# A change to a kernel

A Trainium2 kernel in raw Bass. Each change is traced through the code before it is run; then its result is given, and at the end why.

## The inputs

From the reference program:

~~~python
kernel_name = 'mk_audio_tower_d2_tok_audfeat1024_r4_a8d014'
~~~

The reference program's inputs, by name, type and shape:

~~~text
x: float32 [64, 32, 125]
L0_tok_W: float32 [256, 512]
L0_attn_W_qkv: float32 [256, 4096]
L0_attn_W_out: float32 [2048, 256]
L0_ffn_router_w: float32 [256, 8]
L0_ffn_w1: float32 [8, 256, 704]
L0_ffn_v1: float32 [8, 256, 704]
L0_ffn_w2: float32 [8, 704, 256]
L0_ffn_bias: float32 [256]
L1_attn_w_attn: float32 [256, 768]
L1_attn_b_attn: float32 [768]
L1_attn_la_attn: float32 [256, 16]
L1_attn_lb_attn: float32 [16, 768]
L1_attn_w_proj: float32 [256, 256]
L1_attn_b_proj: float32 [256]
L1_attn_la_proj: float32 [256, 16]
L1_attn_lb_proj: float32 [16, 256]
L1_attn_kv_scale: float32 []
L1_attn_kv_zero_point: float32 []
L1_ffn_W1: float32 [1024, 256]
L1_ffn_b1: float32 [1024]
L1_ffn_W2: float32 [256, 1024]
L1_ffn_b2: float32 [256]
~~~

## The kernel

This version passes the check below. Parts that the changes do not touch are left out, as marked.

~~~python
from contextlib import ExitStack
import concourse.bass as bass
from concourse import mybir
F32 = mybir.dt.float32
BF16 = mybir.dt.bfloat16
I32 = mybir.dt.int32
U32 = mybir.dt.uint32
ALU = mybir.AluOpType
ACT = mybir.ActivationFunctionType
AX = mybir.AxisListType
RMAX = bass.bass_isa.ReduceOp.max
P = 128
B, S, D = 64, 15, 256
T = B * S
NC = 2
TC = T // NC
GRP = 4 * S
NG = T // GRP
GC = NG // NC
GP = 64
NT = T // 120
DK = D // P
KT_TOK = 512 // P
NPAIR = 8
HD0 = 64
NE, F = 8, 704
WE_COLS = DK * 2 * F + 6 * D
W2_AT = DK * 2 * F
EPS = 1e-5
MAGIC = 1.5 * 2.0 ** 23
TOPK = 2
NH1, HD1 = 16, 16
NU = NT // 2
LORA, LORA_SCALE = 16, 2.0
H1 = 1024
HM = H1 // P
NSLOT = (TOPK * T) // P + NE - 1
FH = F // 2
TT = 120
LOGITS_LESS, CHOSEN = 2, 12
def build(nc, a, out):
    ctx = ExitStack()
    with ctx:
        def sb(name, shape, dt=F32):
            return ctx.enter_context(nc.sbuf_tensor(name, shape, dt))
        def sem(name):
            return ctx.enter_context(nc.semaphore(name))
        ps = ctx.enter_context(nc.psum_tensor("ps", [P, 8, 512], F32))
        h = sb("h", [P, DK, T])
        hn_flat = sb("hn", [P, DK * NG * GP])
        hn = hn_flat[:, :].rearrange("p (k g t) -> p k g t", k=DK, g=NG)
        hn_dense = hn_flat[:, 0:DK * T].rearrange("p (k t) -> p k t", k=DK)
        ident = sb("ident", [P, P])
        mean_w = sb("mean_w", [P, P])
# ... lines 55 to 59 left out
        def cut(n0, n):
            return arena[:, n0:n0 + n]
        QT_AT, KT_AT, PT_AT, V_AT, OT_AT, S_AT = 0, 1920, 2880, 3840, 5888, 7808
        MASK_AT, WQKV_AT, WOUT_AT = 9856, 10816, 11840
# ... lines 64 to 78 left out
        hs = nc.dram_tensor("hs", (T, D), F32, kind="Internal").ap()
        ys = nc.dram_tensor("ys", (TOPK * T + NSLOT * P, D), F32, kind="Internal").ap()
# ... lines 81 to 89 left out
        def small(n0, n, rows=TT):
            return arena[0:rows, 6528 + n0:6528 + n0 + n]
# ... lines 92 to 117 left out
        ROUTE_COLS = TT + 2 * NE * NE + NSLOT + TOPK * NT + P
        route_const = cut(7808, ROUTE_COLS)[0:TT]
        dump_row = cut(7808 + ROUTE_COLS, NSLOT)
        before = route_const[:, 0:TT]
# ... lines 122 to 136 left out
        def lay(n0, n):
            return wide[:, n0:n0 + n]
# ... lines 139 to 150 left out
        w_up_q = lay(32256, 1024).bitcast(BF16).rearrange("p (k n) -> p k n", k=DK)
        w_down_q = lay(33280, 1024).bitcast(BF16).rearrange("p (k n) -> p k n", k=HM)
        stat1 = cut(3840, 384).rearrange("p (u s n) -> p u s n", u=NU, s=3)
        b_q = lay(34304, 2)
        q_stat = lay(34496, 64)
        b_v = lay(0, 256)
        inv_scale = lay(256, 1)
        hid1 = lay(4096, 7680).rearrange("p (m t) -> p m t", m=HM)
        x_q = lay(11904, 960).bitcast(BF16).rearrange("p (k t) -> p k t", k=DK)
        hid_q = lay(12864, 3840).bitcast(BF16).rearrange("p (m t) -> p m t", m=HM)
        x_m = lay(18048, 1920).rearrange("p (k t) -> p k t", k=DK)
        out_sb = lay(20000, 1920).rearrange("p (k t) -> p k t", k=DK)
# ... lines 163 to 170 left out
        ln_var, ln_sd_set, ln_rs_set, hn_set = sem("ln_var"), sem("ln_sd_set"), sem("ln_rs_set"), sem("hn_set")
# ... lines 172 to 182 left out
        turned_to_slots, rows_in_set, rows_out_set, experts_set = (
            sem("turned_to_slots"), sem("rows_in_set"), sem("rows_out_set"), sem("experts_set"))
# ... lines 185 to 204 left out
        up1_done, hid1_set = sem("up1_done"), sem("hid1_set")
        hid_range, hid_all, hid_step, hid_rounded, hid_q_set = (
            sem("hid_range"), sem("hid_all"), sem("hid_step"), sem("hid_rounded"), sem("hid_q_set"))
        down1_done, h_biased, final = sem("down1_done"), sem("h_biased"), sem("final")
        y_mixed, y_turned, h_moe = sem("y_mixed"), sem("y_turned"), sem("h_moe")
        def less1(u):
            return (s1_less_pool, u) if u in (1, 2) else (s1_less, 1 if u == 0 else 2)
        def bank(b, n=TC):
            return ps[:, b, 0:n]
        def ln_pe(pe, l, c, wait_h):
            wait_h(pe, c)
            for k in range(DK):
                mm = pe.matmul(bank(4 + c), mean_w[:, :], h[:, k, c * TC:(c + 1) * TC],
                               start=(k == 0), stop=(k == DK - 1))
            mm.then_inc(ln_mean, 1)
        def ln_pe_var(pe, l, c):
            pe.wait_ge(ln_sq_set, 2 * l + c + 1)
            for t in range(4):
                for k in range(DK):
                    mm = pe.matmul(ps[0:TT, 6 + c, t:t + 1], ln_sq[:, c, k, t * TT:(t + 1) * TT], mean_w[:, 0:1],
                                   start=(k == 0), stop=(k == DK - 1))
            mm.then_inc(ln_var, 1)
        def keep_warm(pe, n, b=7):
            for _ in range(n):
                pe.matmul(bank(b, P), mean_w[:, :], mean_w[:, :], start=True, stop=True)
        def ln_pe_spread(pe, l, c):
            if l == 0 and c == 0:
                pe.wait_ge(ident_in, 16)
            pe.wait_ge(ln_rs_set, 2 * l + c + 1)
            for t in range(4):
                mm = pe.matmul(ps[:, 6 + c, t * TT:(t + 1) * TT], rstd[:, c, t:t + 1].broadcast_to([TT, P]),
                               ident[0:TT, 0:TT], start=True, stop=True)
            mm.then_inc(ln_spread, 1)
        def ln_dve_center(dve, l, c, wait_h):
            wait_h(dve, c)
            dve.wait_ge(ln_mean, 2 * l + c + 1)
            dve.tensor_tensor(ln_xc[:, c, :, :], h[:, :, c * TC:(c + 1) * TC],
                              bank(4 + c).unsqueeze(1).broadcast_to([P, DK, TC]), ALU.subtract).then_inc(ln_xc_set, 1)
        def ln_dve_invert(dve, l, c):
            dve.wait_ge(ln_sd_set, 2 * l + c + 1)
            dve.reciprocal(rstd[:, c, :], rstd[:, c, :]).then_inc(ln_rs_set, 1)
        def ln_dve_scale(dve, l, c):
            dve.wait_ge(ln_spread, 2 * l + c + 1)
            if l == 0 and c == 0:
                dve.wait_ge(hn_zeroed, 1)
            for k in range(DK):
                norm_out = (hn_dense[:, k, c * TC:(c + 1) * TC].rearrange("p (g t) -> p g t", g=GC) if l % 2
                            else hn[:, k, c * GC:(c + 1) * GC, 0:GRP])
                i = dve.tensor_tensor(norm_out,
                                      ln_xc[:, c, k, :].rearrange("p (g t) -> p g t", g=GC),
                                      bank(6 + c).rearrange("p (g t) -> p g t", g=GC), ALU.mult)
            i.then_inc(hn_set, 1)
        def ln_act_square(act, l, c):
            act.wait_ge(ln_xc_set, 2 * l + c + 1)
            act.activation(ln_sq[:, c, :, :], ln_xc[:, c, :, :], ACT.Square).then_inc(ln_sq_set, 1)
        def ln_act_sqrt(act, l, c):
            act.wait_ge(ln_var, 2 * l + c + 1)
            act.activation(rstd[:, c, :], ps[0:TT, 6 + c, 0:4], ACT.Sqrt, bias=eps[0:TT, 0:1]).then_inc(ln_sd_set, 1)
        def added(n, m):
            return DK * NC + DK * n + m + 1
        def h_after_tok(eng, c):
            eng.wait_ge(h_added, DK * (c + 1))
        def h_after_att0(eng, c):
            eng.wait_ge(h_added, added(2 * (NPAIR - 1) + c, DK - 1))
        def h_after_moe(eng, c):
            eng.wait_ge(h_moe, DK * (c + 1))
        def h_after_att1(eng, c):
            eng.wait_ge(h_att1, DK * (c + 1))
        tables = iter(range(12))
        def load_table(act, function):
            n = next(tables)
            act.activation(probe[:, n:n + 1], eps[0:1, :], function)
# ... lines 277 to 291 left out
            def next_out_weights(i):
                sp.wait_ge(wo_done, 4 * i)
                sp.dma_start(w_out, a["w_out"][i]).then_inc(wout_in, 16)
            def next_weights(i):
                sp.wait_ge(qk_done, 6 * i)
                sp.dma_start(w_qkv, a["w_qkv"][i]).then_inc(wqkv_in, 16)
# ... lines 298 to 335 left out
        def _(pe):
# ... lines 337 to 370 left out
            def scores(i, c, first):
                pe.wait_ge(qk_copied, 6 * i + 3 * c + 3)
                for b in range(2):
                    if not (first and c == 0):
                        pe.wait_ge(s_masked, 4 * i + 2 * c - 1 + b)
                    for g in range(4):
                        mm = pe.matmul(ps[0:2 * GRP, 2 + b, g * 120:(g + 1) * 120],
                                       qT[:, c * GC + 4 * b + g, :, :].rearrange("p h q -> p (h q)"),
                                       kB[:, 4 * b + g, :, :].rearrange("p r k -> p (r k)"), start=True, stop=True)
                    mm.then_inc(s_done, 1)
            def values(i):
                for vb in range(2):
                    pe.wait_ge(qk_copied, 6 * i + 2 + vb)
                    for t in range(4):
                        for k in range(DK):
                            mm = pe.matmul(ps[:, 1 - vb, t * P:(t + 1) * P],
                                           hn[:, k, 8 * vb + 2 * t:8 * vb + 2 * t + 2, :],
                                           w_qkv[:, k, 3 * P:4 * P], start=(k == 0), stop=(k == DK - 1))
                    mm.then_inc(v_done, 1)
            def turn_probs(n, c, first=False):
                pe.wait_ge(prob_set, n + 1)
                for b in range(2):
                    if not first:
                        pe.wait_ge(pt_copied, 2 * n - 1 + b)
                        pe.wait_ge(h_added, added(n - 2, b))
                    for g in range(4):
                        mm = pe.transpose(ps[:, 4 + b, g * 120:(g + 1) * 120],
                                          sc[0:120, c, 4 * b + g, :, :], ident[0:120, 0:120])
                    mm.then_inc(t_done, 1)
            def weigh_values(i, n, c, first=False):
                pe.wait_ge(v_copied[c], i + 1)
                for b in range(2):
                    pe.wait_ge(pt_copied, 2 * n + b + 1)
                    if not first:
                        pe.wait_ge(ot_copied, 2 * n - 1 + b)
                    for g in range(4):
                        mm = pe.matmul(ps[:, 6 + b, g * 120:(g + 1) * 120], vB[:, c * GC + 4 * b + g, :],
                                       pT[:, 4 * b + g, :], start=True, stop=True)
                    mm.then_inc(pv_done, 1)
            def project_out(i, n, c, last=False):
# ... lines 411 to 422 left out
            def pair(i, first=False):
# ... lines 424 to 440 left out
                weigh_values(i, 2 * i, 0, first)
            pair(0, first=True)
            with pe.Fori(1, NPAIR) as i:
                pair(i)
            turn_probs(2 * NPAIR - 1, 1)
            project_out(NPAIR - 1, 2 * NPAIR - 2, 0)
            weigh_values(NPAIR - 1, 2 * NPAIR - 1, 1)
            project_out(NPAIR - 1, 2 * NPAIR - 1, 1, last=True)
            for c in range(NC):
                ln_pe(pe, 1, c, h_after_att0)
# ... lines 451 to 456 left out
            for c in range(NC):
                pe.wait_ge(hn_set, 2 + c + 1)
                for t in range(4 * c, 4 * c + 4):
                    for k in range(DK):
                        mm = pe.matmul(ps[0:TT, 4, t * NE:(t + 1) * NE], hn_dense[:, k, t * TT:(t + 1) * TT],
                                       router[:, k, :], start=(k == 0), stop=(k == DK - 1))
                mm.then_inc(logits_done, 1)
            for t in range(NT):
                for k in range(DK):
                    mm = pe.transpose(ps[0:TT, t // 2, (t % 2) * D + k * P:(t % 2) * D + (k + 1) * P],
                                      hn_dense[:, k, t * TT:(t + 1) * TT], ident[:, :])
                if t % 2:
                    mm.then_inc(rows_turned, 1)
            pe.wait_ge(route_step, CHOSEN)
            pos = ps[0:TT, 5, 0:(NT + 1) * NE].rearrange("p (t e) -> p t e", e=NE)
            pe.matmul(pos, ones[:, :], chosen[:, NT, :].unsqueeze(1).broadcast_to([TT, NT + 1, NE]),
                      start=True, stop=False, skip_group_check=True)
            for t in range(NT):
                pe.matmul(pos[:, t + 1:NT + 1, :], ones[:, :],
                          chosen[:, t, :].unsqueeze(1).broadcast_to([TT, NT - t, NE]),
                          start=False, stop=False, skip_group_check=True)
            mm = pe.matmul(pos, before, chosen, start=False, stop=True, skip_group_check=True)
            mm.then_inc(count_done, 1)
            keep_warm(pe, 15)
# ... lines 481 to 488 left out
            def turn_rows(u, b):
                pe.wait_ge(x_loaded[b], 16 * u + 16)
                for k in range(DK):
                    mm = pe.transpose(ps[:, 7, k * P:(k + 1) * P], x_in_sb[:, b, k * P:(k + 1) * P], ident[:, :])
                mm.then_inc(x_turned, 1)
            def up(t, b, e, banks):
                for j in banks:
                    for k in range(DK):
                        mm = pe.matmul(bank(j, FH), x_T[:, b, k, :],
                                       experts[:, e, k * 2 * F + j * FH:k * 2 * F + (j + 1) * FH],
                                       start=(k == 0), stop=(k == DK - 1))
                    mm.then_inc(up_done, 1)
            def expert_at(t):
                return pe.value_load(expert_of[0:1, bass.ds(t, 1)], min_val=0, max_val=NE - 1)
            def turn_hidden(t, b, first=False):
                pe.wait_ge(hid_set, 2 * t + 2)
                if not first:
                    pe.wait_ge(hidT_a, t)
                    pe.wait_ge(hidT_b, t)
                for f in range(6):
                    n = min(P, F - f * P)
                    mm = pe.transpose(ps[0:n, 4 + f // 4, (f % 4) * P:(f % 4 + 1) * P],
                                      hid[:, b, f * P:f * P + n], ident[:, :])
                    if f in (3, 5):
                        mm.then_inc(hid_turned, 1)
            def down(t, b, first=False):
# ... lines 515 to 521 left out
                for f in range(6):
                    n = min(P, F - f * P)
                    mm = pe.matmul(bank(6, D), hid_T[0:n, b, f, :],
                                   experts[0:n, e, W2_AT + f * D:W2_AT + (f + 1) * D], start=(f == 0), stop=(f == 5))
# ... lines 526 to 552 left out
            for k in range(DK):
                for n in range(2):
                    pe.matmul(ps[:, 2 * k + n, 0:384], lora_att_a[:, k * P:(k + 1) * P],
                              lora_att_b[:, n * 384:(n + 1) * 384], start=True, stop=True)
                mm = pe.matmul(bank(4 + k, D), lora_proj_a[:, k * P:(k + 1) * P], lora_proj_b, start=True, stop=True)
            mm.then_inc(lora_done, 1)
            keep_warm(pe, 16)
# ... lines 560 to 575 left out
            def project_qk1(c):
                pe.wait_ge(hn_set, 4 + c + 1)
                for n in range(4):
                    if c == 1 and n >= 2:
                        pe.wait_ge(qk1_copied, 4 + n - 1)
                    for k in range(DK):
                        mm = pe.matmul(bank(n if c == 0 else 5 + 2 * (n % 2)), w_att[:, k, n * P:(n + 1) * P],
                                       hn[:, k, c * GC:(c + 1) * GC, 0:GRP], start=(k == 0), stop=(k == DK - 1))
                    mm.then_inc(proj1_done, 1)
            def values1(c):
                pe.wait_ge(hn_set, 4 + c + 1)
                for t in range(4 * c, 4 * c + 4):
                    if c == 1 and t % 2 == 0:
                        pe.wait_ge(v1_biased, t // 2 - 1)
                    for k in range(DK):
                        mm = pe.matmul(ps[:, 4 + 2 * (t // 2 % 2), (t % 2) * D:(t % 2 + 1) * D],
                                       hn[:, k, 2 * t:2 * t + 2, :], w_att[:, k, 2 * D:3 * D],
                                       start=(k == 0), stop=(k == DK - 1))
                    if t % 2:
                        mm.then_inc(v1_done, 1)
            def scores1(u):
# ... lines 597 to 602 left out
                for n in range(8):
                    al, f, half = n // 4, n // 2 % 2, n % 2
                    g = 4 * u + 2 * al + half
                    for j in range(4):
                        at = (al * 2 + f) * 2 * GRP
                        mm = pe.matmul(ps[64 * half:64 * half + 64, j, at:at + 2 * GRP].rearrange("p (r k) -> p r k", r=2),
                                       q1[32 * j:32 * j + 32, f, g, :],
                                       k1[32 * j:32 * j + 32, :, f, g * GRP:(g + 1) * GRP], start=True, stop=True)
                mm.then_inc(s1_done, 1)
            def attend1(u):
# ... lines 613 to 616 left out
                for n in range(4):
# ... lines 618 to 624 left out
                    mm.then_inc(t1_done, 1)
                pe.wait_ge(v1_copied, min(2, u // 2 + 1))
                pe.wait_ge(pt1_copied, 4 * u + 4)
                if u > 1:
                    pe.wait_ge(ot1_copied, u - 1)
                for f in range(DK):
                    for g in range(4):
                        for j in range(4):
                            mm = pe.matmul(ps[32 * j:32 * j + 32, 6 + u % 2, (4 * f + g) * GRP:(4 * f + g + 1) * GRP],
                                           v1B[:, 4 * u + g, 4 * f + j, :],
                                           pT1[:, u % 2, g // 2, 4 * f + j, (g % 2) * GP:(g % 2) * GP + GRP],
                                           start=True, stop=True)
                mm.then_inc(pv1_done, 1)
            project_qk1(0)
# ... lines 639 to 669 left out
            pe.wait_ge(w_q_set, 2)
            for n in range(NC * HM):
                c, m = n // HM, n % HM
                if m == 0:
                    pe.wait_ge(x_q_set, c + 1)
# ... lines 675 to 679 left out
                mm.then_inc(up1_done, 1)
            pe.wait_ge(hid1_set, HM * NC)
            for k in range(HM):
                pe.wait_ge(hid_q_set, k + 1)
                for c in range(NC):
                    for m in range(DK):
                        mm = pe.matmul(bank(2 * c + m), w_down_q[:, k, m * P:(m + 1) * P],
                                       hid_q[:, k, c * TC:(c + 1) * TC], start=(k == 0), stop=(k == HM - 1))
                        if k == HM - 1:
                            mm.then_inc(down1_done, 1)
        @block.scalar
        def _(act):
# ... lines 692 to 715 left out
            def copy_probs(n, first=False):
                for b in range(2):
                    act.wait_ge(t_done, 2 * n + b + 1)
                    if not first and b == 0:
                        act.wait_ge(pv_done, 2 * n)
                    act.activation(pT[:, 4 * b:4 * b + 4, :], bank(4 + b), ACT.Copy).then_inc(pt_copied, 1)
            def exps(i, c):
                act.wait_ge(s_less, 2 * i + c + 1)
                act.activation(sc[0:120, c, :, :, 0:GRP], sc[0:120, c, :, :, 0:GRP], ACT.Exp).then_inc(exp_done, 1)
# ... lines 725 to 737 left out
            def copy_out(n, c):
                for b in range(2):
                    act.wait_ge(pv_done, 2 * n + b + 1)
                    t0 = c * TC + b * 4 * GRP
                    act.activation(oT[:, :, t0:t0 + 4 * GRP].rearrange("p h (g q) -> p g h q", g=4),
                                   bank(6 + b).rearrange("p (g h q) -> p g h q", g=4, h=2),
                                   ACT.Copy).then_inc(ot_copied, 1)
            def pair(i, first=False):
# ... lines 746 to 758 left out
                copy_out(2 * i, 0)
            pair(0, first=True)
            with act.Fori(1, NPAIR) as i:
                pair(i)
# ... lines 763 to 776 left out
            def copy_x(t, b):
                act.wait_ge(x_turned, t + 1)
                act.activation(x_T[:, b, :, :], bank(7, D), ACT.Copy).then_inc(x_copied, 1)
            def expert_tile(t, b, at=2):
                for j in range(2):
                    act.wait_ge(up_done, 4 * t + j + 1)
                    act.activation(hid[:, b, j * FH:(j + 1) * FH], bank(j, FH), ACT.Gelu).then_inc(gelu_done, 1)
                if at > 0:
                    copy_hidden(t - 1, 1 - b)
                if at != 3:
                    copy_x(t + 1, 1 - b)
            def copy_hidden(t, b):
                act.wait_ge(hid_turned, 2 * t + 1)
                act.activation(hid_T[:, b, 0:4, :], ps[:, 4, :], ACT.Copy).then_inc(hidT_a, 1)
# ... lines 791 to 804 left out
            def copy_qk1(c):
                for n in range(4):
                    act.wait_ge(proj1_done, 4 * c + n + 1)
                    src = bank(n if c == 0 else 5 + 2 * (n % 2)).rearrange("p (g t) -> p g t", g=GC)
                    if n < 2:
                        act.activation(q1[:, n, c * GC:(c + 1) * GC, 0:GRP], src, ACT.Identity,
                                       bias=b_q[:, n:n + 1], scale=HD1 ** -0.5).then_inc(qk1_copied, 1)
                    else:
                        act.activation(kq[:, c, n - 2, :].rearrange("p (g t) -> p g t", g=GC), src, ACT.Identity,
                                       bias=b_qk[:, n:n + 1]).then_inc(qk1_copied, 1)
            def part_keys1(c):
                act.wait_ge(k1_step, 4 * c + 4)
                for r in range(2):
                    i = act.activation(k1[:, r, :, c * TC:(c + 1) * TC], kq[:, c, :, :], ACT.Copy,
                                       scale=parity[:, r:r + 1])
                i.then_inc(k1_set, 1)
            def copy_values1(c):
                act.wait_ge(v1_step, 4 * c + 4)
                act.wait_ge(lay_zeroed, 3)
                for half in range(2):
                    for r in range(2):
                        i = act.activation(
                            v1B[64 * r:64 * r + 64, GC * c + half:GC * (c + 1):2, :, HD1 * r:HD1 * (r + 1)],
                            v1[64 * half:64 * half + 64, 4 * c:4 * c + 4, :]
                            .rearrange("p t (n r d) -> p t n r d", r=2, d=HD1)[:, :, :, r, :], ACT.Copy)
                i.then_inc(v1_copied, 1)
            def exps1(u):
                act.wait_ge(*less1(u))
                part = sc1_rows[u // 2][:, u % 2, :, 0:GRP]
                act.activation(part, part, ACT.Exp).then_inc(exp1_done, 1)
            def copy_probs1(u):
                for n in range(4):
                    act.wait_ge(t1_done, 4 * u + n + 1)
                    act.activation(pT1[:, u % 2, n // 2, 4 * (n % 2):4 * (n % 2) + 4, :], ps[:, 4 + n % 2, :],
                                   ACT.Copy).then_inc(pt1_copied, 1)
            def copy_out1(u):
                act.wait_ge(pv1_done, u + 1)
                act.activation(oT1[:, :, u * 4 * GRP:(u + 1) * 4 * GRP], bank(6 + u % 2), ACT.Copy).then_inc(ot1_copied, 1)
            def copies1(u):
                copy_probs1(u)
                copy_out1(u)
# ... lines 846 to 871 left out
            for c in range(NC):
                act.wait_ge(x_rounded, c + 1)
                act.activation(x_q[:, :, c * TC:(c + 1) * TC], x_m[:, :, c * TC:(c + 1) * TC], ACT.Copy,
                               bias=-MAGIC).then_inc(x_q_set, 1)
            for n in range(NC * HM):
                c, m = n // HM, n % HM
                act.wait_ge(up1_done, n + 1)
                act.activation(hid1[:, m, c * TC:(c + 1) * TC], bank(n % 8), ACT.Gelu, bias=b_up[:, m:m + 1],
                               scale=q_stat[:, 20:21]).then_inc(hid1_set, 1)
            for m in range(HM):
                act.wait_ge(hid_rounded, m + 1)
                act.activation(hid_q[:, m, :], hid1[:, m, :], ACT.Copy, bias=-MAGIC).then_inc(hid_q_set, 1)
        @block.vector
        def _(dve):
# ... lines 886 to 901 left out
            def rows(c):
                return sc[0:120, c, :, :, 0:GRP].rearrange("p g r k -> p (g r) k")
            def stat(c, n):
                return stat0[0:120, c, n, :].unsqueeze(2).broadcast_to([120, 2 * GC, GRP])
            def mask_and_max(i, c, first):
# ... lines 907 to 918 left out
                dve.wait_ge(s_masked, 2 * n + 2)
                dve.tensor_reduce(stat0[0:120, c, 0, :], rows(c), AX.X, ALU.max).then_inc(s_max, 1)
                dve.wait_ge(s_max, n + 1)
                dve.tensor_tensor(rows(c), rows(c), stat(c, 0), ALU.subtract).then_inc(s_less, 1)
            def sums(i, c):
                n = 2 * i + c
                dve.wait_ge(exp_done, n + 1)
                dve.tensor_reduce(stat0[0:120, c, 1, :], rows(c), AX.X, ALU.add).then_inc(sum_done, 1)
                dve.wait_ge(sum_done, n + 1)
                dve.reciprocal(stat0[0:120, c, 2, :], stat0[0:120, c, 1, :]).then_inc(rec_done, 1)
            def copy_values(i, first):
                dve.wait_ge(v_done, 2 * i + 2)
                if first:
                    dve.wait_ge(blocks_zeroed, 1)
                else:
                    dve.wait_ge(pv_done, 4 * i)
                for half in range(2):
                    for r in range(2):
                        ins = dve.tensor_copy(
                            vB[64 * r:64 * r + 64, 8 + half:16:2, 64 * r:64 * r + 64],
                            ps[64 * half:64 * half + 64, 0, 0:512].rearrange("p (t r d) -> p t r d", t=4, r=2)[:, :, r, :])
                ins.then_inc(v_copied[1], 1)
            def add_out(i, c, last=False):
                n = 2 * i + c
                for m in range(DK):
                    dve.wait_ge(wo_done, 2 * n + m + 1)
                    part = h[:, m, c * TC:(c + 1) * TC]
                    dve.tensor_tensor(part, bank(m if last else 4 + m), part, ALU.add).then_inc(h_added, 1)
            def pair(i, first=False):
# ... lines 948 to 959 left out
                sums(i, 1)
            pair(0, first=True)
            with dve.Fori(1, NPAIR) as i:
                pair(i)
            add_out(NPAIR - 1, 0)
            add_out(NPAIR - 1, 1, last=True)
            for c in range(NC):
                ln_dve_center(dve, 1, c, h_after_att0)
# ... lines 968 to 971 left out
            def step(ins):
                nonlocal steps
                steps += 1
                ins.then_inc(route_step, 1)
                dve.wait_ge(route_step, steps)
            def over(x, axis, shape):
                return x.unsqueeze(axis).broadcast_to(shape)
            dve.wait_ge(logits_done, NC)
            logits = ps[0:TT, 4, 0:NT * NE].rearrange("p (t e) -> p t e", t=NT)
            dve.wait_ge(route_const_in, 32)
            step(dve.tensor_reduce(top, logits, AX.X, ALU.max))
            step(dve.tensor_tensor(prob, logits, over(top, 2, [TT, NT, NE]), ALU.subtract))
            assert steps == LOGITS_LESS
            dve.wait_ge(route_exp, 1)
            step(dve.tensor_reduce(norm[:, 0, :], prob, AX.X, ALU.add))
            step(dve.reciprocal(norm[:, 1, :], norm[:, 0, :]))
            step(dve.tensor_tensor(prob, prob, over(norm[:, 1, :], 2, [TT, NT, NE]), ALU.mult))
# ... lines 989 to 992 left out
            step(dve.tensor_tensor(cmp_a[0:TT], cmp_a[0:TT], cmp_b[0:TT], ALU.add))
            step(dve.tensor_reduce(rank, cmp_a[0:TT], AX.X, ALU.add))
            step(dve.memset(chosen[:, NT, :], 0.0))
            step(dve.tensor_scalar(chosen[:, 0:NT, :], rank, float(TOPK), None, ALU.is_lt))
# ... lines 997 to 1003 left out
            step(dve.tensor_tensor(ends_by, over(n_tiles, 1, [TT, NE, NE]), upto, ALU.mult))
            step(dve.tensor_reduce(ends, ends_by, AX.X, ALU.add))
            step(dve.tensor_tensor(begins, ends, n_tiles, ALU.subtract))
            step(dve.scalar_tensor_tensor(slot, over(begins, 1, [TT, NT, NE]), float(P),
                                          ps[0:TT, 5, 0:NT * NE].rearrange("p (t e) -> p t e", t=NT),
                                          ALU.mult, ALU.add))
            step(dve.tensor_tensor(picked[:, 0], pick, over(slot, 1, [TT, TOPK, NT, NE]), ALU.mult))
            step(dve.tensor_reduce(slots_f, picked[:, 0], AX.X, ALU.add))
            step(dve.tensor_scalar(slot_tile, slots_f, (P - 1) / 2, 1.0 / P, ALU.subtract, ALU.mult))
            step(dve.tensor_scalar(slot_tile, slot_tile, MAGIC, MAGIC, ALU.add, ALU.subtract))
            dve.scalar_tensor_tensor(slot_row, slot_tile, -float(P), slots_f, ALU.mult, ALU.add).then_inc(places_set, 1)
            step(dve.tensor_tensor(picked[:, 1], pick, over(prob, 1, [TT, TOPK, NT, NE]), ALU.mult))
            step(dve.tensor_reduce(gates, picked[:, 1], AX.X, ALU.add))
            hot = [TT, TOPK * NT, NSLOT]
            step(dve.tensor_tensor(tile_hot[0:TT, :, 0, :], over(slot_tile, 2, hot), over(tile_no, 1, hot), ALU.is_equal))
# ... lines 1019 to 1024 left out
            step(dve.tensor_tensor(ended, over(ends, 1, [TT, NSLOT, NE]), over(tile_no, 2, [TT, NSLOT, NE]), ALU.is_le))
            step(dve.tensor_reduce(expert_f, ended, AX.X, ALU.add))
            dve.tensor_scalar(expert_of[:, :], expert_f[0:1, :], NE - 1.0, None, ALU.min).then_inc(experts_set, 1)
            dve.wait_ge(turned_to_slots, 1)
            number = ps[:, 6, 0:NSLOT]
            work = slot_work[:, 0, :]
            step(dve.tensor_scalar(work, number, T + 0.5, -float(T), ALU.is_gt, ALU.mult))
            step(dve.scalar_tensor_tensor(work, number, -1.0, work, ALU.add, ALU.add))
            dve.tensor_scalar(row_in[:, :], work, 0.0, None, ALU.max).then_inc(rows_in_set, 1)
            empty = slot_work[:, 1, :]
            step(dve.tensor_scalar(empty, number, 0.0, None, ALU.is_equal))
# ... lines 1036 to 1038 left out
            def add_moe(c):
                dve.wait_ge(y_turned, 4 * c + 4)
                for m in range(DK):
                    part = h[:, m, c * TC:(c + 1) * TC]
                    dve.scalar_tensor_tensor(part, bank(2 * c + m), moe_bias[:, m:m + 1], part,
                                             ALU.add, ALU.add).then_inc(h_moe, 1)
            def gate_values(t, b):
                for j in range(2):
                    dve.wait_ge(gelu_done, 2 * t + j + 1)
                    dve.wait_ge(up_done, 4 * t + j + 3)
                    part = hid[:, b, j * FH:(j + 1) * FH]
                    dve.tensor_tensor(part, bank(2 + j, FH), part, ALU.mult).then_inc(hid_set, 1)
            def copy_turned(t, b):
                dve.wait_ge(hid_turned, 2 * t + 2)
                dve.tensor_copy(hid_T[:, b, 4, :], ps[:, 5, 0:P])
                dve.tensor_copy(hid_T[0:F - 5 * P, b, 5, :], ps[0:F - 5 * P, 5, P:2 * P]).then_inc(hidT_b, 1)
            def copy_y(u, b, first=False):
                dve.wait_ge(down_done, 2 * u + b + 1)
                if not first:
                    dve.wait_ge(y_stored[b], 16 * u)
                dve.tensor_scalar(y_sb[:, b, :], bank(6, D), slot_gate[:, bass.ds(2 * u + b, 1)], None, ALU.mult)\
                    .then_inc(y_copied, 1)
            def expert_tile(u, b, first=False):
                copy_turned(2 * u + b - 1, 1 - b)
                gate_values(2 * u + b, b)
                copy_y(u + b - 1, 1 - b, first)
            gate_values(0, 0)
            expert_tile(0, 1, first=True)
            expert_tile(1, 0, first=True)
            expert_tile(1, 1)
            with dve.Fori(2, NSLOT // 2) as u:
# ... lines 1070 to 1098 left out
            for w, wide_w in enumerate((w_up, w_down)):
                dve.tensor_reduce(q_stat[:, w:w + 1], wide_w, AX.X, ALU.max, apply_absolute_value=True).then_inc(w_max, 1)
            def to_levels(x, steps, n):
                for s1, s2, op0, op1 in ((inv_scale, kv_zero, ALU.mult, ALU.add), (0.0, 255.0, ALU.max, ALU.min),
                                         (MAGIC, MAGIC, ALU.add, ALU.subtract),
                                         (kv_zero, kv_scale, ALU.subtract, ALU.mult)):
                    dve.tensor_scalar(x, x, s1, s2, op0, op1).then_inc(steps, 1)
                    n += 1
                    dve.wait_ge(steps, n)
            def bias_values1(c):
                for n in range(2):
                    dve.wait_ge(v1_done, 2 * c + n + 1)
                    dve.tensor_tensor(v1[:, 4 * c + 2 * n:4 * c + 2 * n + 2, :],
                                      ps[:, 4 + 2 * n, :].rearrange("p (t n) -> p t n", t=2),
                                      b_v.unsqueeze(1).broadcast_to([P, 2, D]), ALU.add).then_inc(v1_biased, 1)
            def keys1(c):
                dve.wait_ge(qk1_copied, 4 * c + 4)
                to_levels(kq[:, c, :, :], k1_step, 4 * c)
            def values1(c):
                dve.wait_ge(v1_biased, 2 * c + 2)
                to_levels(v1[:, 4 * c:4 * c + 4, :], v1_step, 4 * c)
            def rows1(u):
                return sc1_rows[u // 2][:, u % 2, :, 0:GRP]
            def stats1(u, n):
                return stat1[:, u, n, :].unsqueeze(2).broadcast_to([P, 2 * NH1, GRP])
            def mask_and_max1(u):
# ... lines 1125 to 1135 left out
                dve.wait_ge(s1_masked, u + 1)
                dve.tensor_reduce(stat1[:, u, 0, :], rows1(u), AX.X, ALU.max).then_inc(s1_max, 1)
                if u not in (1, 2):
                    dve.wait_ge(s1_max, u + 1)
                    dve.tensor_tensor(rows1(u), rows1(u), stats1(u, 0), ALU.subtract).then_inc(s1_less, 1)
            def sums1(u):
                dve.wait_ge(exp1_done, u + 1)
                dve.tensor_reduce(stat1[:, u, 1, :], rows1(u), AX.X, ALU.add).then_inc(sum1_done, 1)
                dve.wait_ge(sum1_done, u + 1)
                dve.reciprocal(stat1[:, u, 2, :], stat1[:, u, 1, :]).then_inc(rec1_done, 1)
# ... lines 1146 to 1163 left out
            dve.wait_ge(w_all, 1)
            dve.tensor_scalar(q_stat[:, 4:6], q_stat[:, 2:4], 1.0 / 127.0, 1e-8, ALU.mult, ALU.max).then_inc(w_step, 1)
            dve.wait_ge(w_step, 1)
            dve.reciprocal(q_stat[:, 6:8], q_stat[:, 4:6]).then_inc(w_step, 1)
            dve.wait_ge(w_step, 2)
            for w, wide_w in enumerate((w_up, w_down)):
                dve.tensor_scalar(wide_w, wide_w, q_stat[:, 6 + w:7 + w], MAGIC, ALU.mult, ALU.add).then_inc(w_step, 1)
            dve.wait_ge(w_step, 4)
            for w, wide_w in enumerate((w_up, w_down)):
                dve.tensor_scalar(wide_w, wide_w, MAGIC - 127.0, MAGIC + 127.0, ALU.max, ALU.min).then_inc(w_rounded, 1)
            for c in range(NC):
                for m in range(DK):
                    dve.wait_ge(out1_done, 2 * c + m + 1)
                    part = h[:, m, c * TC:(c + 1) * TC]
                    dve.scalar_tensor_tensor(part, bank(2 * c + m), b_proj[:, m:m + 1], part, ALU.add, ALU.add)\
                        .then_inc(h_att1, 1)
            for c in range(NC):
                ln_dve_center(dve, 3, c, h_after_att1)
            for c in range(NC):
                ln_dve_invert(dve, 3, c)
                ln_dve_scale(dve, 3, c)
                dve.wait_ge(hn_set, 6 + c + 1)
                part = hn_dense[:, :, c * TC:(c + 1) * TC]
                dve.tensor_reduce(q_stat[:, 12 + c:13 + c], part, AX.XY, ALU.max).then_inc(x_range, 1)
                dve.tensor_reduce(q_stat[:, 14 + c:15 + c], part, AX.XY, ALU.min, negate=True).then_inc(x_range, 1)
            def levels(at, all_reduced, step_sem, n):
                dve.wait_ge(all_reduced, 1)
                def col(i):
                    return q_stat[:, at + i:at + i + 1]
                def then(ins):
                    nonlocal n
                    n += 1
                    ins.then_inc(step_sem, 1)
                    dve.wait_ge(step_sem, n)
                then(dve.tensor_tensor(col(2), col(0), col(1), ALU.add))
                then(dve.tensor_scalar(col(2), col(2), 1.0 / 255.0, 1e-8, ALU.mult, ALU.max))
                then(dve.reciprocal(col(3), col(2)))
                then(dve.tensor_scalar(col(4), col(1), col(3), MAGIC, ALU.mult, ALU.add))
                then(dve.tensor_scalar(col(4), col(4), MAGIC, -128.0, ALU.subtract, ALU.add))
                then(dve.tensor_scalar(col(4), col(4), -128.0, 127.0, ALU.max, ALU.min))
                then(dve.tensor_scalar(col(5), col(4), -1.0, MAGIC - 128.0, ALU.mult, ALU.add))
                then(dve.tensor_scalar(col(6), col(4), -1.0, MAGIC + 127.0, ALU.mult, ALU.add))
                return n
            dve.wait_ge(x_range, 4)
            dve.tensor_reduce(q_stat[:, 8:10], q_stat[:, 12:16].rearrange("p (w c) -> p w c", w=2), AX.X, ALU.max)\
                .then_inc(x_range, 1)
            levels(24, x_all, x_step, 0)
            dve.tensor_tensor(q_stat[:, 20:21], q_stat[:, 26:27], q_stat[:, 4:5], ALU.mult).then_inc(x_step, 1)
            for c in range(NC):
                part = x_m[:, :, c * TC:(c + 1) * TC]
                dve.tensor_scalar(part, hn_dense[:, :, c * TC:(c + 1) * TC], q_stat[:, 27:28], MAGIC,
                                  ALU.mult, ALU.add).then_inc(x_step, 1)
                dve.wait_ge(x_step, 10 + c)
                dve.tensor_scalar(part, part, q_stat[:, 29:30], q_stat[:, 30:31], ALU.max, ALU.min).then_inc(x_rounded, 1)
            for n in range(HM):
                c, m = n // 4, n % 4 * 2
                dve.wait_ge(hid1_set, 2 * n + 2)
                part = hid1[:, m:m + 2, c * TC:(c + 1) * TC]
                dve.tensor_reduce(q_stat[:, 32 + n:33 + n], part, AX.XY, ALU.max)
                i = dve.tensor_reduce(q_stat[:, 40 + n:41 + n], part, AX.XY, ALU.min, negate=True)
            i.then_inc(hid_range, 1)
            dve.wait_ge(hid_range, 1)
            dve.tensor_reduce(q_stat[:, 10:12], q_stat[:, 32:48].rearrange("p (w m) -> p w m", w=2), AX.X, ALU.max)\
                .then_inc(hid_range, 1)
            levels(48, hid_all, hid_step, 0)
            dve.tensor_tensor(q_stat[:, 21:22], q_stat[:, 50:51], q_stat[:, 5:6], ALU.mult).then_inc(hid_step, 1)
            for m in range(HM):
                row = hid1[:, m, :]
                dve.tensor_scalar(row, row, q_stat[:, 51:52], MAGIC, ALU.mult, ALU.add).then_inc(hid_step, 1)
                if m > 0:
                    row = hid1[:, m - 1, :]
                    dve.wait_ge(hid_step, 9 + m)
                    dve.tensor_scalar(row, row, q_stat[:, 53:54], q_stat[:, 54:55], ALU.max, ALU.min).then_inc(hid_rounded, 1)
            dve.wait_ge(hid_step, 9 + HM)
            row = hid1[:, HM - 1, :]
            dve.tensor_scalar(row, row, q_stat[:, 53:54], q_stat[:, 54:55], ALU.max, ALU.min).then_inc(hid_rounded, 1)
            for n in range(4):
                c, m = n // 2, n % 2
                dve.wait_ge(down1_done, n + 1)
                dve.wait_ge(h_biased, n + 1)
                i = dve.scalar_tensor_tensor(out_sb[:, m, c * TC:(c + 1) * TC], bank(n), q_stat[:, 21:22],
                                             h[:, m, c * TC:(c + 1) * TC], ALU.mult, ALU.add)
                if m == DK - 1:
                    i.then_inc(final, 1)
        @block.gpsimd
        def _(pool):
            pool.memset(ones[:, :], 1.0).then_inc(ones_set, 1)
            pool.wait_ge(tok_done, DK * NC)
            pool.memset(kB, 0.0).then_inc(keys_zeroed, 1)
            pool.wait_ge(hn_set, 2)
            pool.memset(vB, 0.0).then_inc(blocks_zeroed, 1)
            pool.memset(sc[:, :, :, :, GRP:GP], 0.0).then_inc(blocks_zeroed, 1)
            def normalise(i, c):
                n = 2 * i + c
                pool.wait_ge(rec_done, n + 1)
                part = sc[0:120, c, :, :, 0:GRP].rearrange("p g r k -> p (g r) k")
                pool.tensor_tensor(part, part, stat0[0:120, c, 2, :].unsqueeze(2).broadcast_to([120, 2 * GC, GRP]),
                                   ALU.mult).then_inc(prob_set, 1)
            with pool.Fori(0, NPAIR) as i:
                normalise(i, 0)
                normalise(i, 1)
            def load_rows(t):
                pool.indirect_dma_start(
                    out=x_in_sb[:, t % 2, :], out_offset=None, in_=hs,
                    in_offset=bass.IndirectOffsetOnAxis(ap=row_in[:, t:t + 1], axis=0)).then_inc(x_loaded[t % 2], 16)
            def store_rows(t):
                pool.wait_ge(y_copied, t + 1)
                pool.indirect_dma_start(
                    out=ys, out_offset=bass.IndirectOffsetOnAxis(ap=row_out[:, t:t + 1], axis=0),
                    in_=y_sb[:, t % 2, :], in_offset=None).then_inc(y_stored[t % 2], 16)
            pool.wait_ge(rows_stored, 16)
            pool.wait_ge(rows_in_set, 1)
            load_rows(0)
            load_rows(1)
            pool.wait_ge(rows_out_set, 1)
            for t in range(2, NSLOT):
                pool.wait_ge(x_turned, t - 1)
                load_rows(t)
                store_rows(t - 2)
            store_rows(NSLOT - 2)
            store_rows(NSLOT - 1)
            pool.wait_ge(down_done, NSLOT)
            pool.memset(q1[:, :, :, GRP:GP], 0.0).then_inc(lay_zeroed, 1)
            pool.memset(v1B, 0.0).then_inc(lay_zeroed, 1)
            pool.memset(sc1_rows[0][:, :, :, GRP:GP], 0.0).then_inc(lay_zeroed, 1)
            pool.wait_ge(w_max, 2)
            pool.partition_all_reduce(q_stat[:, 2:4], q_stat[:, 0:2], P, RMAX).then_inc(w_all, 1)
            pool.wait_ge(hn_set, 6)
            pool.memset(sc1_rows[1][:, :, :, GRP:GP], 0.0).then_inc(late_zeroed, 1)
            def normalise1(u):
                pool.wait_ge(rec1_done, u + 1)
                part = sc1_rows[u // 2][:, u % 2, :, 0:GRP]
                pool.tensor_tensor(part, part, stat1[:, u, 2, :].unsqueeze(2).broadcast_to([P, 2 * NH1, GRP]),
                                   ALU.mult).then_inc(prob1_set, 1)
            def subtract_max1(u):
                pool.wait_ge(s1_max, u + 1)
                part = sc1_rows[u // 2][:, u % 2, :, 0:GRP]
                pool.tensor_tensor(part, part, stat1[:, u, 0, :].unsqueeze(2).broadcast_to([P, 2 * NH1, GRP]),
                                   ALU.subtract).then_inc(s1_less_pool, 1)
            subtract_max1(1)
            normalise1(0)
            subtract_max1(2)
            normalise1(1)
            normalise1(2)
            for c in range(NC):
                pool.wait_ge(ln_xc_set, 2 * 3 + c + 1)
                for m in range(DK):
                    part = h[:, m, c * TC:(c + 1) * TC]
                    pool.tensor_scalar(part, part, b_down[:, m:m + 1], None, ALU.add).then_inc(h_biased, 1)
            pool.wait_ge(x_range, 5)
            pool.partition_all_reduce(q_stat[:, 24:26], q_stat[:, 8:10], P, RMAX).then_inc(x_all, 1)
            pool.wait_ge(hid_range, 2)
            pool.partition_all_reduce(q_stat[:, 48:50], q_stat[:, 10:12], P, RMAX).then_inc(hid_all, 1)
def position_table():
    import numpy as np
    pos = np.arange(S, dtype=np.float32)[:, None]
    div = np.exp(np.arange(0, D, 2, dtype=np.float32) * np.float32(-(np.log(10000.0) / D)))
    pe = np.zeros((S, D), dtype=np.float32)
    pe[:, 0::2] = np.sin(pos * div)
    pe[:, 1::2] = np.cos(pos * div)
    return pe
def layer0_mask():
    import numpy as np
    slopes = (np.float64(2.0) ** (-2.0 ** -2.0)) ** np.arange(1, 33, dtype=np.float32)
    slopes = slopes.astype(np.float32)
    b, t = np.divmod(np.arange(GRP), S)
    seen = (b[:, None] == b[None, :]) & (t[:, None] >= t[None, :])
    rel = (t[None, :] - t[:, None]).astype(np.float32)
    m = np.empty((2, GRP, 16, GRP), np.float32)
    for hq in range(2):
        for kv in range(16):
            m[hq, :, kv, :] = np.where(seen, slopes[2 * kv + hq] * rel, np.float32(-1e30))
    return m.reshape(120, 8, 2, GRP)
def layer1_masks():
    import numpy as np
    b, t = np.divmod(np.arange(GRP), S)
    seen = (b[:, None] == b[None, :]) & (t[:, None] >= t[None, :])
    m = np.zeros((2, GP, GRP), np.float32)
    m[:, 0:GRP, :] = np.where(seen, np.float32(0), np.float32(-1e30))
    odd = (np.arange(P) // HD1) % 2
    return np.concatenate([np.stack([1 - odd, odd], axis=1).astype(np.float32), m.reshape(P, GRP)], axis=1)
def kernel(**inputs):
    import numpy as np
    import concourse.bacc as bacc
    from concourse.bass_utils import run_bass_kernel_spmd as run
    v = {k: np.asarray(x) for k, x in inputs.items()}
    x = v["x"]
    xp = np.concatenate([x, np.repeat(x[..., -1:], 8, axis=-1)], axis=-1)
    idx = np.arange(S)[:, None] * 8 + np.arange(16)[None, :]
    feats = xp[:, :, idx].transpose(3, 1, 0, 2).reshape(KT_TOK, P, NC, TC)
    arrays = {
        "x_patches": feats.transpose(1, 2, 0, 3),
        "w_tok": v["L0_tok_W"].T.reshape(KT_TOK, P, D).transpose(1, 0, 2),
        "pos_enc": position_table().T.reshape(DK, P, S).transpose(1, 0, 2),
        "identity": np.eye(P, dtype=np.float32),
        "mask0": layer0_mask(),
    }
    w = v["L0_attn_W_qkv"].reshape(DK, P, 4096)
    q = w[:, :, 0:2048].reshape(DK, P, NPAIR, 2, 2, HD0).transpose(2, 1, 0, 4, 3, 5).reshape(NPAIR, P, DK, 256)
    k_ = w[:, :, 2048:3072].reshape(DK, P, NPAIR, P).transpose(2, 1, 0, 3)
    v_ = w[:, :, 3072:4096].reshape(DK, P, NPAIR, P).transpose(2, 1, 0, 3)
    arrays["w_qkv"] = np.concatenate([q, k_, v_], axis=3)
    arrays["w_out"] = v["L0_attn_W_out"].reshape(NPAIR, 2, 2, HD0, D).transpose(0, 1, 3, 2, 4).reshape(NPAIR, P, 2, D)
    w1 = v["L0_ffn_w1"].reshape(NE, DK, P, F).transpose(0, 2, 1, 3)
    v1 = v["L0_ffn_v1"].reshape(NE, DK, P, F).transpose(0, 2, 1, 3)
    w2 = np.zeros((NE, 6 * P, D), np.float32)
    w2[:, 0:F] = v["L0_ffn_w2"]
# ... lines 1371 to 1376 left out
    arrays["route_const"] = np.concatenate([
        (r120[:, None] < r120[None, :]).astype(np.float32), np.tile(row, (TT, 1)),
        (1 + TT * np.arange(TOPK * NT)[None, :] + r120[:, None]).astype(np.float32),
        np.tile(np.arange(P, dtype=np.float32), (TT, 1))], axis=1)
# ... lines 1381 to 1385 left out
    arrays["small1"] = np.concatenate([
        v["L1_attn_b_attn"][0:2 * D].reshape(4, P).T, v["L1_attn_b_proj"].reshape(DK, P).T,
        v["L1_ffn_b1"].reshape(HM, P).T, v["L1_ffn_b2"].reshape(DK, P).T,
        np.broadcast_to(v["L1_attn_kv_scale"].reshape(1, 1), (P, 1)),
        np.broadcast_to(v["L1_attn_kv_zero_point"].reshape(1, 1), (P, 1)), layer1_masks()], axis=1)
    arrays["b_v"] = np.broadcast_to(v["L1_attn_b_attn"][2 * D:], (P, D))
    arrays["w_up"] = v["L1_ffn_W1"].T.reshape(DK, P, H1).transpose(1, 0, 2).reshape(P, DK * H1)
    arrays["w_down"] = v["L1_ffn_W2"].T.reshape(HM, P, D).transpose(1, 0, 2).reshape(P, HM * D)
    arrays["experts"] = np.concatenate([np.concatenate([w1, v1], axis=3).reshape(NE, P, DK * 2 * F),
                                        w2.reshape(NE, P, 6 * D)], axis=2)
    nc = bacc.Bacc("TRN2", target_bir_lowering=False, num_devices=1)
    sent, aps = {}, {}
    for name, x in arrays.items():
        x = np.ascontiguousarray(x)
        sent[name + "_dram"] = x
        aps[name] = nc.dram_tensor(name + "_dram", x.shape, mybir.dt.from_np(x.dtype), kind="ExternalInput").ap()
    out = nc.dram_tensor("out_dram", (P, DK, T), F32, kind="ExternalOutput").ap()
# ... lines 1403 to 1407 left out
~~~

## The check

Each version is built for the chip and then run in the instruction-level simulator with its race detector on. The run must end, and the outputs must be finite and agree with the reference within bounds. A version can fail by a data race, a semaphore race, a deadlock, NaN or inf, wrong values, a read of memory that it has not written, or a refusal by the build. The simulator fills memory that was never written with NaN and refuses most reads of bytes that still belong to an earlier tile.

## Change 1, to the kernel above

~~~diff
--- before.py
+++ after.py
@@ -1219,8 +1219,10 @@
                 c, m = n // 4, n % 4 * 2
                 dve.wait_ge(hid1_set, 2 * n + 2)
                 part = hid1[:, m:m + 2, c * TC:(c + 1) * TC]
-                dve.tensor_reduce(q_stat[:, 32 + n:33 + n], part, AX.XY, ALU.max)
-                i = dve.tensor_reduce(q_stat[:, 40 + n:41 + n], part, AX.XY, ALU.min, negate=True)
+                dve.tensor_scalar(hn_dense[:, :, 0:TC], part, 1.0, -3.0e38, ALU.mult, ALU.max,
+                                  accum_out=q_stat[:, 32 + n:33 + n])
+                i = dve.tensor_scalar(hn_dense[:, :, TC:2 * TC], part, -1.0, -3.0e38, ALU.mult, ALU.max,
+                                      accum_out=q_stat[:, 40 + n:41 + n])
             i.then_inc(hid_range, 1)
             dve.wait_ge(hid_range, 1)
             dve.tensor_reduce(q_stat[:, 10:12], q_stat[:, 32:48].rearrange("p (w m) -> p w m", w=2), AX.X, ALU.max)\
~~~

### Trace

1. The diff has one hunk, in the vector stream's loop `for n in range(HM)`. Two `tensor_reduce` calls (max, negated min) become two `tensor_scalar` calls with `accum_out` into the same columns `q_stat[:, 32 + n]` and `q_stat[:, 40 + n]`. Each also gains a full-size output: `hn_dense[:, :, 0:TC]` and `hn_dense[:, :, TC:2 * TC]`. No wait or increment changes, and no PSUM is touched.

2. Shapes. T = 64·15 = 960 and TC = 480, so `part` is [128, 2, 480]. `hn_dense` is [128, 2, 960], so each half is [128, 2, 480] and matches. `hn_flat` has 2·16·64 = 2048 columns and `hn_dense` uses 1920, so everything is in bounds. Both operands are fp32 in SBUF, legal for VectorE, and no space is added.

3. Values. Is the arithmetic the same? The first call gives x·1.0 = x, and reducing with max gives max x. The second gives -x, and its max is -min x, which is what `ALU.min, negate=True` left. This needs the accumulator to fold with the second op. The Trainium skill does not say which op the accumulator uses. The -3.0e38 seed fits a max fold and is finite. No fault is shown here.

4. Is `hn_dense` still needed by others? Its layer-3 readers are the range reductions, covered by `dve.wait_ge(x_range, 4)`, and the two quantising calls into `x_m`. `x_step` stands at 8 after `levels`, 9 after column 20, 10 after c=0 and 11 after c=1. `dve.wait_ge(x_step, 10 + c)` ends at 11, so both reads have finished. PE and the output addition use `x_q`, `hid_q` and `h`, not `hn_dense`. The old contents are dead before trip 0.

5. The statistics columns. Columns 32..39 and 40..47 are each written once. The final `i.then_inc(hid_range, 1)` comes from n=7's second call, followed by `dve.wait_ge(hid_range, 1)` before columns 32:48 are read. The one increment follows the same sixteen producers as before. The Trainium skill describes an op with an accumulator output as a main instruction and an accumulator read; the increment belongs to that op. The count stays 1, then 2 after the combining reduction, which meets Pool's `wait_ge(hid_range, 2)`.

6. The new outputs by trip:
   - n=0: c=0, m=0, waits `hid1_set` 2, writes columns 0:480 and then 480:960 of both k rows.
   - n=1: m=2, waits 4, writes 0:480 and 480:960 again.
   - n=4: c=1, m=0, waits 10, same two ranges.
   - n=7: m=6, waits 16, same ranges.

   Within one trip the halves are disjoint. Across trips the same bytes are written eight times.

7. Does anything order n=0's write of 0:480 before n=1's? Neither call on trip 0 increments a semaphore; only n=7's second one does. The wait between them is `dve.wait_ge(hid1_set, 2 * n + 2)`, met by `act.activation(hid1[...]).then_inc(hid1_set, 1)`. That ACT stream waits only `up1_done`, from PE, and nothing printed in that chain depends on the trip-0 range instruction. The wait therefore orders ACT before VectorE and says nothing of VectorE's own earlier write.

8. Does queue order close it? The Trainium skill gives VectorE a strict FIFO, and says the next op normally starts after the pipe empties, but warns that this DRAIN is a start-to-start gap and not a data-visibility fence. Its measured hazard is a read after write, which one intervening op removed; here one different call lies between the two writes. A chip fault is thus not shown, yet no semaphore relation exists for the detector to find. Elsewhere `load_table` avoids unsynchronised rewrites: it gives each call its own `probe[:, n:n + 1]`. The old reductions wrote distinct columns, so they never raised the matter.

9. Later neighbours. `hid1` rows are rewritten only after `hid_range` 1 and then `levels`, so the reads of `part` are complete. The scratch is never read, so even a reordered overwrite could not change an output. No wait or increment changes, hence no deadlock path appears.

10. Weighing. Shapes, liveness and counts close. The accumulator fold remains unstated. The strongest exposure is the repeated write of `hn_dense[:, :, 0:TC]` on trips 0 and 1 (and likewise the other half) with no completion wait between them. It exists on every schedule, though whether the detector accepts FIFO order for two writes on one engine is not settled by the printed lines. The forecast is a write-after-write data race, with a pass as the main alternative.

Verdict before the run: it fails with a data race (chance of passing: 39 in 100).

### Result

The version failed with a data race.

~~~text
RaceCondition: Single-core race (core 0)
WRITE(hn) without proper synchronization with prior op WRITE(hn) which is DVE instruction #454, but this WRITE is only synchronized with DVE instructions through #453.
Prior Instruction I-3264 : DVE TensorScalarPtr wait:S[hid1_set]>=2 out=[dt.float32@hn_set:[[2048, 128], [960, 2], [1, 480]], dt.float32@experts_set+34528:[[34816, 128], [1, 1]]] in=[dt.float32@experts_set+4096:[[34816, 128], [960, 2], [1, 480]], 1, -300000000000000000000000000000000000000] op0=AluOpType.mult reverse0=False op1=AluOpType.max reverse1=False apply_transpose=False is_tensor_scalar_addr=False is_scalar_tensor_tensor=False is_tensor_tensor_scan=False negate_second_output=False 
Current Instruction I-3267 : DVE TensorScalarPtr wait:S[hid1_set]>=4 out=[dt.float32@hn_set:[[2048, 128], [960, 2], [1, 480]], dt.float32@experts_set+34529:[[34816, 128], [1, 1]]] in=[dt.float32@experts_set+6016:[[34816, 128], [960, 2], [1, 480]], 1, -300000000000000000000000000000000000000] op0=AluOpType.mult reverse0=False op1=AluOpType.max reverse1=False apply_transpose=False is_tensor_scalar_addr=False is_scalar_tensor_tensor=False is_tensor_tensor_scan=False negate_second_output=False 
~~~

## Trying a fix

Step 7 found this fault: prior DVE instruction #454 (I-3264, `hid1_set` >= 2) is n=0's write of `hn_dense[:, :, 0:TC]`, and I-3267 (`hid1_set` >= 4) is n=1's. The current write is synchronized only through #453, so trip 0 lacks a completion wait.

~~~diff
--- before.py
+++ after.py
@@ -1219,4 +1219,6 @@
                 c, m = n // 4, n % 4 * 2
                 dve.wait_ge(hid1_set, 2 * n + 2)
+                if n > 0:
+                    dve.wait_ge(hid_range, n)
                 part = hid1[:, m:m + 2, c * TC:(c + 1) * TC]
                 dve.tensor_scalar(hn_dense[:, :, 0:TC], part, 1.0, -3.0e38, ALU.mult, ALU.max,
@@ -1224,6 +1226,6 @@
                 i = dve.tensor_scalar(hn_dense[:, :, TC:2 * TC], part, -1.0, -3.0e38, ALU.mult, ALU.max,
                                       accum_out=q_stat[:, 40 + n:41 + n])
-            i.then_inc(hid_range, 1)
-            dve.wait_ge(hid_range, 1)
+                i.then_inc(hid_range, 1)
+            dve.wait_ge(hid_range, HM)
             dve.tensor_reduce(q_stat[:, 10:12], q_stat[:, 32:48].rearrange("p (w m) -> p w m", w=2), AX.X, ALU.max)\
                 .then_inc(hid_range, 1)
@@ -1315,5 +1317,5 @@
             pool.wait_ge(x_range, 5)
             pool.partition_all_reduce(q_stat[:, 24:26], q_stat[:, 8:10], P, RMAX).then_inc(x_all, 1)
-            pool.wait_ge(hid_range, 2)
+            pool.wait_ge(hid_range, HM + 1)
             pool.partition_all_reduce(q_stat[:, 48:50], q_stat[:, 10:12], P, RMAX).then_inc(hid_all, 1)
 def position_table():
~~~

Each trip's second call now increments `hid_range`, and trip n waits for n, so both halves written on the previous trip have completed. The count reaches HM = 8 after the loop and 9 after the combining reduction, which Pool now awaits; a left-out user of the semaphore is unlikely. The main risk is a second fault that the race hid: an accumulator that does not fold with the second op would give wrong ranges. Chance of passing: 79 in 100.

The patched version passed the check.

The pass confirms that the completion wait between trips closes the race and that the accumulators give the right ranges in the simulator; the patched version was not run on a chip. The patch cures the fault and keeps both new calls. It also orders one trip's second call before the next trip's first, which write different halves; that is more order than the reported pair needs. The forecast guessed at left-out lines in calling another user of `hid_range` unlikely; the pass shows no clash.

## Why change 1 failed

The rule behind the message: a VectorE write over an earlier VectorE write of the same SBUF bytes needs a wait or an explicit drain between them; queue order does not count. It is not a rule for every engine: the matmuls of `keep_warm` rewrite one PSUM bank with no wait between them, in a kernel that passes. The replaced `tensor_reduce` calls needed none between trips, because each wrote its own `q_stat` column.

No chip harm is shown: no printed line reads the scratch afterwards, and if no left-out line does, the order of these writes could not alter an output.

The trace in hindsight. Step 7 decided it, and its account of `hid1_set` holds.

Step 10 left open whether the detector accepts queue order for two writes on one engine; the result settles that for these two VectorE writes it does not. Step 3's doubt about which op the accumulator folds with is settled for the simulator by the patched version, which keeps the same ops and operands. Step 9's point that the scratch is never read holds for the printed lines, and it bears on chip harm only. Step 4's statement that PE uses `x_q` and not `hn_dense` rests partly on left-out lines of the PE stream; the deciding step 7 speaks only of printed lines.

To carry over. When a VectorE reduction is replaced by an op that also writes a full-size output into reused scratch, check that each rewrite comes after an explicit drain or a wait on a semaphore whose increment shows the earlier write complete, even though both writes are in VectorE's own queue.
